# A change to a kernel

A Trainium2 kernel in raw Bass. Each change is traced through the code before it is run; then its result is given, and at the end why.

## The inputs

From the reference program:

~~~python
kernel_name = 'mk_adaln_ffn_d4_seqx_r8_6ba9fa'
~~~

The reference program's inputs, by name, type and shape:

~~~text
x: float32 [64, 32, 128]
cond_8: float32 [64, 8]
L0_cond_weight: float32 [8, 128, 128]
L0_cond_mask: float32 [128, 128]
L0_cond_bias: float32 [128]
L0_ffn_Wg: float32 [8, 128]
L0_ffn_ln_scale: float32 [8, 128]
L0_ffn_ln_bias: float32 [8, 128]
L0_ffn_W1: float32 [8, 128, 32]
L0_ffn_b1: float32 [8, 32]
L0_ffn_W2: float32 [8, 32, 128]
L0_ffn_b2: float32 [8, 128]
L1_cond_skill_gate: float32 [8, 128, 512]
L1_cond_skill_up: float32 [8, 128, 512]
L1_cond_skill_down: float32 [8, 512, 128]
L1_cond_shared_gate: float32 [128, 512]
L1_cond_shared_up: float32 [128, 512]
L1_cond_shared_down: float32 [512, 128]
L1_ffn_gate_w: float32 [128, 32]
L1_ffn_shared_gate_w: float32 [128, 256]
L1_ffn_shared_up_w: float32 [128, 256]
L1_ffn_shared_down_w: float32 [256, 128]
L1_ffn_routed_gate_w: float32 [32, 128, 256]
L1_ffn_routed_up_w: float32 [32, 128, 256]
L1_ffn_routed_down_w: float32 [32, 256, 128]
L2_cond_W_base: float32 [128, 128]
L2_cond_b_base: float32 [128]
L2_cond_As: float32 [8, 16, 128]
L2_cond_Bs: float32 [8, 128, 16]
L2_ffn_weight: float32 [128, 128]
L2_ffn_ln_gamma: float32 [128]
L2_ffn_ln_beta: float32 [128]
L3_cond_W_up: float32 [8, 256, 128]
L3_cond_b_up: float32 [8, 256]
L3_cond_W_gate: float32 [8, 256, 128]
L3_cond_b_gate: float32 [8, 256]
L3_cond_W_down: float32 [8, 128, 256]
L3_cond_b_down: float32 [8, 128]
L3_ffn_k0: bool [256, 512]
L3_ffn_k1: bool [512, 512]
L3_ffn_k2: bool [512, 128]
L3_ffn_s0: float32 []
L3_ffn_s1: float32 []
L3_ffn_s2: float32 []
~~~

## The kernel

This version passes the check below. Parts that the changes do not touch are left out, as marked.

~~~python
from contextlib import ExitStack
import numpy as np
import concourse.bass as bass
from concourse import mybir
F32 = mybir.dt.float32
F32R = mybir.dt.float32r
BF16 = mybir.dt.bfloat16
I32 = mybir.dt.int32
U8 = mybir.dt.uint8
ALU = mybir.AluOpType
ENGINE = mybir.EngineType
ACT = mybir.ActivationFunctionType
AX_X = mybir.AxisListType.X
P = 128
NSEQ, SEQ = 64, 32
NTOK = NSEQ * SEQ
NT = NTOK // P
SPT = P // SEQ
CH = 512
NC = NTOK // CH
TPC = CH // P
E = 8
H0 = 32
I1 = 512
EF, IF = 32, 256
# ... lines 26 to 28 left out
def worst_groups(rows, experts, size):
    return (rows + experts * (size - 1)) // size
G1 = worst_groups(2 * NSEQ, E, SPT)
G3 = worst_groups(NSEQ, E, SPT)
GF = NT + EF - 1
# ... lines 34 to 37 left out
AHEAD = 4
RING1, RINGF, RING3, RINGX = 6, 12, 8, 4
MAGIC = 1.5 * 2.0 ** 23
B1, BF = I1 // P, IF // P
EARLY = NC // 2
UNIT_G1 = NC * B1
UNIT_FS = UNIT_G1 + G1
UNIT_FR = UNIT_FS + EARLY * BF
UNIT_FT = UNIT_FR + GF
UNIT_G3 = UNIT_FT + (NC - EARLY) * BF
SINK_G1 = NC
SINK_FS = SINK_G1 + G1
SINK_FR = SINK_FS + EARLY
SINK_FT = SINK_FR + GF
HALF = (P - 1) / 2
def f32_constants():
    p = np.arange(P)[:, None]
    q = np.arange(P)[None, :]
    return {
        "ident": (p == q),
        "ones": np.ones((P, P)),
        "rank_up": np.repeat(np.arange(E)[None, :] == p, R2, 1),
        "place": np.tile(np.arange(SPT * G1)[None, :], (P, 1)),
        "spill": np.tile(NTOK + SEQ * (np.arange(SPT * G1)[None, :] % (2 * SPT)), (P, 1)),
        "group": np.tile(np.arange(max(G1, GF, G3))[None, :], (P, 1)),
        "steps_seq": np.tile(SPT * np.arange(NSEQ // SPT)[None, :], (P, 1)),
        "rev": np.tile(EF - np.arange(EF)[None, :], (P, 1)),
        "lane": p,
        "lane_less": p - MAGIC,
        "iota_mid": np.tile(np.arange(P)[None, :] - HALF, (P, 1)),
# ... lines 68 to 72 left out
def bf16_constants():
    p = np.arange(P)[:, None]
    q = np.arange(P)[None, :]
    return {
        "ident": (p == q),
        "before": (p < q),
        "not_before": -1.0 * (p >= q),
        "ones": np.ones((P, P)),
        "index": p,
        "spread": np.repeat(np.arange(E)[None, :] == p, H0, 1),
    }
def packed(parts, dtype):
    at, where = 0, {}
    for name, a in parts.items():
        where[name] = (at, a.shape[1])
        at += a.shape[1]
    return np.ascontiguousarray(np.concatenate([np.asarray(a, np.float32) for a in parts.values()], 1)).astype(dtype), where
def constants():
    return packed(f32_constants(), np.float32), packed(bf16_constants(), mybir.dt.np(BF16))
class Steps:
    def __init__(self, sem):
        self.sem, self.n = sem, 0
    def __call__(self, instruction):
        instruction.then_inc(self.sem, 1)
        self.n += 1
        return self.n
class Signals(dict):
    def __init__(self, nc, ctx):
        super().__init__()
        self.nc, self.ctx = nc, ctx
    def __missing__(self, name):
        self[name] = self.ctx.enter_context(self.nc.semaphore(name))
        return self[name]
def at_least(e, sem, value):
    if value > 0:
        e.wait_ge(sem, value)
def bc(ap, n):
    return ap.unsqueeze(2).broadcast_to([ap.shape[0], ap.shape[1], n])
def bm(ap, m):
    return ap.unsqueeze(1).broadcast_to([ap.shape[0], m, ap.shape[1]])
def split(ap, m):
    return ap.rearrange("p (m n) -> p m n", m=m)
def tiles_of(ap):
    return ap.rearrange("(t p) d -> p t d", p=P)
def rows_of(ap):
    return ap.rearrange("e p n -> (e p) n")
def block(b):
    return slice(b * P, (b + 1) * P)
def chunk(c):
    return slice(c * CH, (c + 1) * CH)
def run(chain):
    for _ in chain:
        pass
def interleave(chains):
    now = 0
    while chains:
        chains = [(at, c) for at, c in chains if now < at or next(c, run) is not run]
        now += 1
class Core:
    pass
def start(nc, ctx, A, out, where32, where16):
    core = Core()
    core.nc, core.ctx, core.A, core.out = nc, ctx, A, out
    core.where32, core.where16 = where32, where16
    core.S = Signals(nc, ctx)
    memory(core)
    return core
def memory(core):
# ... lines 141 to 143 left out
    core.ctx.enter_context(nc.sbuf_tensor("arena", [P, (nc.sbuf_bytes_remaining - 128) // 4], F32))
    size_of = {F32: 4, F32R: 4, BF16: 2, I32: 4, U8: 1}
    top = [base]
    def put(name, shape, dt=F32, at=top):
        tensor = nc.alloc_sbuf_tensor_at(name, shape, dt, offset=at[0])
        at[0] += -(-int(np.prod(shape[1:])) * size_of[dt] // 32) * 32
        return tensor
    core.cst = put("cst", [P, sum(n for _, n in core.where32.values())])
    core.csb = put("csb", [P, sum(n for _, n in core.where16.values())], BF16)
    core.xT = put("xT", [P, NTOK])
    core.mixT = put("mixT", [P, NTOK + 2 * P])
    core.small = put("small", [P, 2048])
    core.scratch = put("scratch", [P, 1088])
    core.ints = put("ints", [P, 1024], I32)
    core.hotb1 = put("hotb1", [P, E], BF16)
    core.hotb3 = put("hotb3", [P, E], BF16)
    core.at1 = put("at1", [P, SPT * G1], BF16)
    core.at3 = put("at3", [P, SPT * G3], BF16)
    core.xg = put("xg", [P, RINGX, P])
    core.gated = put("gated", [P, 2, I1])
    core.hid = put("hid", [P, 3, I1])
    core.compared = put("compared", [P, NT * EF])
    core.hotF = put("hotF", [P, NT * EF], BF16)
    core.upto = put("upto", [P, (2 + EF) * NT], BF16)
    core.shared1 = put("shared1", [P, W1C])
    core.sharedF = put("sharedF", [P, W1F])
    core.adaT = put("adaT", [P, P])
    core.wbT = put("wbT", [P, P])
    core.adbT = put("adbT", [P, P])
    core.bb2 = put("bb2", [3, 3 * P])
    core.bb2p = put("bb2p", [3, 3 * P], BF16)
    core.bb2r = put("bb2r", [3, P], BF16)
    core.lng2 = put("lng2", [P, 2])
    core.wraw = put("wraw", [P, P])
    core.wq = put("wq", [P, P])
    core.s3 = put("s3", [P, 3])
    core.w3 = put("w3", [P, RING3, W3C])
    ring, feed = top[0], top[0] + RING1 * W1C * 4
    core.w1 = put("w1", [P, RING1, W1C])
    core.wf = put("wf", [P, RINGF, W1F], at=[ring])
    core.bhi = put("bhi", [P, 2, 4 * CH], F32R, at=[ring])
    core.blo = put("blo", [P, 2, 4 * CH], F32R, at=[ring + 8 * CH * 4])
    assert max(16 * CH * 4, RINGF * W1F * 4) <= RING1 * W1C * 4
    at = [feed]
    core.l0w = put("l0w", [P, (E + 1) * P], at=at)
    core.maskT = core.l0w[:, E * P:]
    core.cond_all = put("cond_all", [P, E * NSEQ], at=at)
    core.scaled = put("scaled", [P, 2, E, CH], at=at)
    core.l0p = put("l0p", [P, L0P], at=at)
    core.w10, core.w20 = core.l0p[:, 0:E * H0], split(core.l0p[:, E * H0:E * H0 + 2 * P], 2)
    core.lnsT, core.wg0, core.b10, core.l0b = (core.l0p[:, L0P - b:L0P - a] for a, b in (
        (E + 3, 3 * E + 3), (3, E + 3), (1, 3), (0, 1)))
    core.b10s = put("b10s", [P, 2], at=at)
    core.w10s = put("w10s", [P, E * H0], at=at)
    core.w10b = put("w10b", [P, E * H0], at=at)
    core.b20 = put("b20", [E, 3 * P], at=at)
    core.b20p = put("b20p", [E, 3 * P], BF16, at=at)
    core.oh0 = put("oh0", [P, NT * E], BF16, at=at)
    core.ohT = put("ohT", [E, NTOK], BF16, at=at)
    core.gated0 = put("gated0", [P, 2, CH], at=at)
    core.h0 = put("h0", [P, 2, 2, CH], at=at)
    core.yT = put("yT", [P, NTOK], at=at)
    core.xhat = put("xhat", [P, NT, P], at=at)
    assert at[0] <= end, (at[0], end)
    at = [feed]
    core.mix_rows = put("mix_rows", [P, NT, P], at=at)
    core.sorted_rows = put("sorted_rows", [P, NT, P], at=at)
    core.sortedT = put("sortedT", [P, NTOK], at=at)
    core.routed = put("routed", [P, NTOK], at=at)
    there = [at[0]]
    core.lanes_hot = put("lanes_hot", [P, NT, P], BF16, at=there)
    core.tiles_hot = put("tiles_hot", [P, NT, 2 * NT], BF16, at=there)
    core.rows2 = put("rows2", [P, NT, P], at=at)
    assert there[0] <= at[0]
    core.xn = put("xn", [P, NTOK], at=at)
    core.hsT = put("hsT", [P, NC, CH], at=at)
    core.kraw = put("kraw", [P, 2 * F3 + 4 * F3 + 4 * P], U8, at=at)
    core.kf = put("kf", [P, 2 * F3], at=at)
    core.diag = split(core.kf[:, :], 2)
    core.w3a = put("w3a", [P, F3], F32R, at=at)
    core.w3b = put("w3b", [P, 4 * F3], F32R, at=at)
    core.w3d = put("w3d", [P, 4 * P], F32R, at=at)
    assert at[0] <= end, (at[0], end)
    at = [feed]
    core.ahi = put("ahi", [P, 2, 4 * CH], F32R, at=at)
    core.alo = put("alo", [P, 2, 4 * CH], F32R, at=at)
    core.uhi = put("uhi", [P, NTOK], F32R, at=at)
    core.ulo = put("ulo", [P, NTOK], F32R, at=at)
    core.uT = core.mixT
    core.x_out = split(core.mixT[:, 0:NTOK], NT)
    core.bank = [core.ctx.enter_context(nc.psum_tensor(f"bank{i}", [P, CH], F32)) for i in range(8)]
    core.small_at = core.ints_at = 0
    def dram(name, n):
        return nc.dram_tensor(name, [n, P], F32).ap()
    core.mix_dram = dram("mix_dram", NTOK)
    core.routed_dram = dram("routed_dram", NTOK)
    small_tiles(core)
def c32(core, name, rows=P):
    at, n = core.where32[name]
    return core.cst[0:rows, at:at + n]
def c16(core, name, rows=P):
    at, n = core.where16[name]
    return core.csb[0:rows, at:at + n]
def some(core, n):
    core.small_at += n
    assert core.small_at <= core.small.shape[1], core.small_at
    return core.small[:, core.small_at - n:core.small_at]
def some_ints(core, n):
    at = core.ints_at
    core.ints_at += -(-n // 4) * 4
    assert core.ints_at <= core.ints.shape[1], core.ints_at
    return core.ints[:, at:at + n]
def small_tiles(core):
    core.cond2, core.condT, core.gate_w, core.halves = some(core, E), some(core, NSEQ), some(core, EF), some(core, NT)
    core.minus1, core.ex, core.warm = some(core, 1), some(core, E), some(core, 1)
    core.wpair, core.hpair, core.hfirst = some(core, 1), some(core, E), some(core, E)
    core.wones, core.atf = core.scratch[:, 0:P], core.scratch[:, P:P + SPT * G1]
    core.route1, core.route3 = Core(), Core()
    for r, groups in ((core.route1, G1), (core.route3, G3)):
        r.groups = groups
        r.hot, r.hotb, r.at = ((core.hpair, core.hotb1, core.at1) if r is core.route1 else
                               (core.hfirst, core.hotb3, core.at3))
        r.upto, r.place = some(core, E), some(core, 1)
        r.src, r.dst, r.first = some_ints(core, SPT * groups), some_ints(core, SPT * groups), some_ints(core, groups)
    core.scale1 = some(core, SPT * G1)
    core.var = [some(core, TPC) for _ in range(2 * NC)]
    core.rstd = [some(core, TPC) for _ in range(2 * NC)]
    core.stats0, core.best0, core.stats2 = some(core, 6 * NT), some(core, NT), some(core, 6 * NT)
    core.bestF, core.score = some(core, NT), some(core, NT)
    core.sourceF, core.firstF, core.tileF = some_ints(core, NT), some_ints(core, GF), some_ints(core, GF)
    core.ofpair, core.begunF = some(core, 2 * P)[0:EF, :], some(core, GF)[0:EF, :]
    core.maskF = some(core, GF)
    core.absw, core.wx, core.top2, core.top_row = some(core, 1), some(core, NSEQ), some(core, 1), some(core, 1)
    core.beta, core.most, core.least = some(core, 1), some(core, 1), some(core, 1)
    core.last_scale = some(core, 1)
def entries(core, engine, table, first, n, most):
    return core.nc.values_load_multi_w_load_instructions(
        table[0:1, first:first + n], engines=(engine,), min_val=0, max_val=most,
        skip_runtime_bounds_check_because="the routing makes these entries with minima and maxima")[1]
def uses(slot, n, ring):
    return (n - slot + ring - 1) // ring
def pair_ring(core, p):
    k = p % RINGF
    return (core.S[f"got_w1_{k}"], uses(k, G1, RING1)) if k < RING1 else (core.S[f"got_wf_{k}"], 0)
def rounds_of(c):
    return 2 + E // 2 * (c + 1)
LAYER1_ROUND = 2 + E // 2 * NC
def sync_program(core, e):
    A, S = core.A, core.S
    e.dma_start(core.xT[:, chunk(0)], A["xT"][:, chunk(0)]).then_inc(S["got_xT0"], 16)
    e.dma_start(core.cond_all[:, :], A["cond_all"].partition_broadcast(P)).then_inc(S["got_cond_all"], 16)
    e.dma_start(core.cond2[0:NSEQ, :], A["cond"]).then_inc(S["got_cond"], 16)
    e.dma_start(core.cond2[NSEQ:P, :], A["cond"]).then_inc(S["got_cond"], 16)
    e.dma_start(core.xT[:, chunk(2)], A["xT"][:, chunk(2)]).then_inc(S["got_xT2"], 16)
    e.dma_start(core.cst[:, :], A["cst"]).then_inc(S["got_cst"], 16)
    e.dma_start(core.shared1[:, :], A["w1c"][0]).then_inc(S["got_shared1"], 16)
    for to, of in ((core.adaT[:, :], A["adaT"]), (core.wbT[:, :], A["wbT"]), (core.adbT[:, :], A["adbT"]),
                   (core.bb2[:, 0:P], A["bb2"].partition_broadcast(3)), (core.lng2[:, :], A["lng2"]), (core.wraw[:, :], A["wraw"])):
# ... lines 302 to 309 left out
        row, = entries(core, ENGINE.SP, core.route1.first, g, 1, E * P)
# ... lines 311 to 318 left out
    for c in range(NC):
        e.wait_ge(S["mix_rows"], c + 1)
        e.dma_start(tiles_of(core.mix_dram[c * CH:(c + 1) * CH]), core.mix_rows[:, c * TPC:(c + 1) * TPC, :]).then_inc(S["kept_mix"], 16)
    e.wait_ge(S["firstF"], 1)
    e.wait_ge(S["down"], UNIT_FS)
# ... lines 324 to 328 left out
        row, = entries(core, ENGINE.SP, core.firstF, p, 1, EF * P)
# ... lines 330 to 332 left out
    for c in range(NC):
        e.dma_start(core.rows2[:, c * TPC:(c + 1) * TPC, :], tiles_of(core.routed_dram[c * CH:(c + 1) * CH])).then_inc(S[f"back_{c}"], 16)
    for i in range(RING3, G3):
        e.wait_ge(S[f"sink3_{i % 2}"], (i - RING3) // 2 + 1)
# ... lines 337 to 341 left out
def sync_third(core, e, i):
    row, = entries(core, ENGINE.SP, core.route3.first, i, 1, (E - 1) * P)
    e.dma_start(core.w3[:, i % RING3, :], rows_of(core.A["w3c"])[bass.ds(row, P), :]).then_inc(core.S[f"got_w3_{i % RING3}"], 16)
def gpsimd_program(core, e):
    S = core.S
# ... lines 347 to 377 left out
def gpsimd_power(core, e, n):
    e.wait_ge(core.S["var"], n + 1)
    e.tensor_tensor(core.rstd[n], core.var[n], core.halves[:, 0:TPC], ALU.pow).then_inc(core.S["rstd"], 1)
def gpsimd_columns(core, e, r, g):
    for s, at in enumerate(entries(core, ENGINE.Pool, r.src, SPT * g, SPT, NTOK - SEQ)):
        made = e.tensor_copy(core.xg[:, g % RINGX, s * SEQ:(s + 1) * SEQ], core.xT[:, bass.ds(at, SEQ)])
    made.then_inc(core.S["xg"], 1)
def tensor_program(core, e):
    interleave([(2, tensor_maps(core, e)), (1, tensor_routing(core, e)),
                *((rounds_of(c), tensor_layer0(core, e, c)) for c in range(NC)),
                (LAYER1_ROUND, tensor_mixture1(core, e))])
    tensor_ffn1(core, e)
    tensor_layer2(core, e)
    tensor_mixture3(core, e)
    tensor_ffn3(core, e)
def transposes(core, e, k, of):
    for t in range(TPC):
        last = e.transpose(core.bank[k][:, block(t)], of(t), c32(core, "ident"))
    return last
def tensor_maps(core, e):
    S, bank = core.S, core.bank
# ... lines 399 to 411 left out
def tensor_routing(core, e):
# ... lines 413 to 415 left out
    for nth, r in ((1, core.route1), (2, core.route3)):
        W = SPT * r.groups
# ... lines 418 to 424 left out
        e.wait_ge(S["route_hot"], nth)
        e.matmul(b[:, 0:E], c16(core, "before"), r.hotb[:, :], start=True, stop=True)
        e.matmul(b[:, E:2 * E], c16(core, "ones"), r.hotb[:, :], start=True, stop=True).then_inc(S["route_ranks"], 1)
        yield
        yield
        e.wait_ge(S["route_at"], nth)
        e.matmul(b[0:1, 0:W], c16(core, "index"), r.at[:, :], start=True, stop=True)
        made = e.matmul(b[0:1, 160:160 + W], c16(core, "ones")[:, 0:1], r.at[:, :], start=True, stop=True)
        if nth == 1:
            made = e.matmul(b[:, 320:320 + W], core.wones, core.atf, start=True, stop=True)
        made.then_inc(S["route_pairs"], 1)
        yield
        yield
    e.wait_ge(S["route_read"], 2)
    e.wait_ge(S["got_kept"], 32)
    e.matmul(b[:, 0:NSEQ], c32(core, "rank_up", E), core.condT[0:E, :], start=True, stop=True)
    yield
    yield
    e.wait_ge(S["absw"], 1)
    e.matmul(b[:, NSEQ:NSEQ + 1], c32(core, "ones"), core.absw, start=True, stop=True).then_inc(S["prepared2"], 1)
def tensor_layer0(core, e, c):
    S, bank = core.S, core.bank
# ... lines 447 to 450 left out
    if c == 0:
        e.wait_ge(S["w10b"], 1)
        e.wait_ge(S["got_cst"], 16)
        for h in range(2):
            made = e.matmul(bank[6][:, h:h + 1], core.w10b[:, block(h)], c32(core, "ones")[:, 0:1], start=True, stop=True)
        made.then_inc(S["b10_shift"], 1)
    e.wait_ge(S["yT"], c + 1)
# ... lines 458 to 461 left out
    for t in range(TPC):
        made = e.matmul(bank[b2][:, t * E:(t + 1) * E], core.yT[:, tile[t]], core.wg0, start=True, stop=True)
    made.then_inc(S["logits0"], 1)
    at_least(e, S["x1"], c - 1)
# ... lines 466 to 470 left out
    e.wait_ge(S["hot0"], c + 1)
    half = bank[b2][0:E, 0:CH // 2].bitcast(BF16)
    for t in range(TPC):
        j = c * TPC + t
        made = e.transpose(half[:, block(t)], core.oh0[:, j * E:(j + 1) * E], c16(core, "ident"))
    made.then_inc(S["oh_turned"], 1)
    e.wait_ge(S["xhat"], c + 1)
# ... lines 478 to 483 left out
    for h, k, k2 in ((0, b0, b2), (1, b3, b1)):
# ... lines 485 to 489 left out
        elif c == 3:
            yield
            e.wait_ge(S["gelu0"], 2 * c + 1)
        e.matmul(bank[k][:, :], core.w10s[:, block(h)], core.yT[:, chunk(c)], start=True, stop=True).then_inc(S["up0"], 1)
        e.wait_ge(S["ohT"], c + 1)
        e.matmul(bank[k2][:, :], core.csb[0:E, spread + h * P:spread + (h + 1) * P], core.ohT[:, chunk(c)],
                 start=True, stop=True).then_inc(S["spread0"], 1)
    yield
    e.wait_ge(S["b20p"], 1)
    e.wait_ge(S["h0"], 2 * c + 2)
    to = bank[b1][:, :]
    for h in range(2):
        e.matmul(to, core.w20[:, h, :], core.h0[:, i, h, :], start=h == 0, stop=False)
    for n in range(3):
        made = e.matmul(to, core.b20p[:, block(n)], core.ohT[:, chunk(c)], start=False, stop=n == 2)
    made.then_inc(S["out0"], 1)
def tensor_first(core, e, n, w, width, xT, wide):
    S, bank = core.S, core.bank
    if wide:
        g, u, at = n % 2, 2 + n % 2, 0
    else:
        g = u = n % 4
        at = width
    for b in range(width // P):
        e.matmul(bank[g][:, block(b)], w[:, block(b)], xT, start=True, stop=True)
    for b in range(width // P):
        made = e.matmul(bank[u][:, at + b * P:at + (b + 1) * P], w[:, width + b * P:width + (b + 1) * P], xT, start=True, stop=True)
    made.then_inc(S["gu"], 1)
def tensor_first_shared(core, e, n, w, b, width, xT):
    S, bank = core.S, core.bank
    e.matmul(bank[n % 2][:, :], w[:, block(b)], xT, start=True, stop=True)
    e.matmul(bank[2 + n % 2][:, :], w[:, width + b * P:width + (b + 1) * P], xT, start=True, stop=True).then_inc(S["gu"], 1)
def tensor_mixture1(core, e):
    S, bank = core.S, core.bank
    def first_products(n):
        if n == 0:
            e.wait_ge(S["got_shared1"], 16)
            e.wait_ge(S["h0"], 5)
        elif n == 1:
            e.wait_ge(S["x1"], 3)
        at_least(e, S["hid"], n - 1)
        if n < UNIT_G1:
            c, b = divmod(n, B1)
            e.wait_ge(S["x1"], c + 1)
            tensor_first_shared(core, e, n, core.shared1, b, I1, core.xT[:, chunk(c)])
        else:
            g = n - UNIT_G1
            e.wait_ge(S[f"got_w1_{g % RING1}"], 16 * (g // RING1 + 1))
            e.wait_ge(S["xg"], g + 1)
            tensor_first(core, e, n, core.w1[:, g % RING1, :], I1, core.xg[:, g % RINGX, :], True)
    def second_products(n):
        e.wait_ge(S["hid"], n + 1)
        if n < UNIT_G1:
            c, b = divmod(n, B1)
            if b == 0:
                if c == 0:
                    e.wait_ge(S["yT"], 4)
                elif c == 1:
                    e.wait_ge(S["x1"], 4)
                at_least(e, S["sink"], c - 1)
            e.matmul(bank[4 + c % 2][:, :], core.shared1[:, 2 * I1 + b * P:2 * I1 + (b + 1) * P], core.hid[:, n % 3, :],
                     start=b == 0, stop=b == B1 - 1).then_inc(S["down"], 1)
        else:
            g = n - UNIT_G1
            s = SINK_G1 + g
            e.wait_ge(S["sink"], s - 1)
            for b in range(B1):
                made = e.matmul(bank[4 + s % 2][:, 0:P], core.w1[:, g % RING1, 2 * I1 + b * P:2 * I1 + (b + 1) * P],
                                core.hid[:, n % 3, block(b)], start=b == 0, stop=b == B1 - 1)
            made.then_inc(S["down"], 1)
    for n in range(UNIT_FS + 2):
        if n < UNIT_FS:
            first_products(n)
        if 1 <= n <= UNIT_G1:
            second_products(n - 1)
        elif n >= UNIT_G1 + 2:
            second_products(n - 2)
        yield
def tensor_ffn1(core, e):
    S, bank = core.S, core.bank
    def shared_first(n, c, b):
        e.wait_ge(S["hid"], n - 1)
        if n == UNIT_FS:
            e.wait_ge(S["got_sharedF"], 16)
        tensor_first_shared(core, e, n, core.sharedF, b, IF, core.mixT[:, chunk(c)])
    def shared_second(n, s, b):
        if b == 0:
            e.wait_ge(S["sink"], s - 1)
        e.wait_ge(S["hid"], n + 1)
        e.matmul(bank[4 + s % 2][:, :], core.sharedF[:, 2 * IF + b * P:2 * IF + (b + 1) * P], core.hid[:, n % 3, :],
                 start=b == 0, stop=b == BF - 1).then_inc(S["down"], 1)
    core.tensor_shared_first, core.tensor_shared_second = shared_first, shared_second
    def first_products(m):
        shared_first(UNIT_FS + m, *divmod(m, BF))
    def second_products(m):
        c, b = divmod(m, BF)
        shared_second(UNIT_FS + m, SINK_FS + c, b)
    def turn_mixture(c):
        if c == 0:
            e.wait_ge(S["prepared2_read"], 1)
        at_least(e, S["mix_rows"], c)
        transposes(core, e, 7, lambda t: core.mixT[:, block(c * TPC + t)]).then_inc(S["mix_turned"], 1)
    e.wait_ge(S["sink"], SINK_FS)
    for j in range(NT):
        made = e.matmul(split(bank[6][:, :], EF)[:, :, j], core.mixT[:, block(j)], core.gate_w, start=True, stop=True)
    made.then_inc(S["logitsF"], 1)
    first_products(0)
    turn_mixture(0)
    first_products(1)
    e.wait_ge(S["uptoF"], 1)
    for k in range(3):
        e.matmul(bank[5][0:EF, k:k + 1], split(core.upto[:, (2 - k) * NT:(2 - k + EF) * NT], EF)[:, :, NT - 1],
                 c16(core, "ones")[:, 0:1], start=True, stop=True)
    e.matmul(bank[6][:, :], c16(core, "not_before"), core.hotF[:, :], start=True, stop=False)
    e.matmul(bank[6][:, :], c16(core, "ones"), core.upto[:, 2 * NT:], start=False, stop=True).then_inc(S["rankedF"], 1)
    turn_mixture(1)
    second_products(0)
    turn_mixture(2)
    first_products(2)
    turn_mixture(3)
    for j in range(NT):
        if j % (NT // 2) == 0:
            e.wait_ge(S["lanes_hot"], 1 + j // (NT // 2))
        made = e.matmul(bank[6][:, 0:2 * NT], core.lanes_hot[:, j, :], core.tiles_hot[:, j, :], start=j == 0, stop=j == NT - 1)
    made.then_inc(S["sourced"], 1)
    e.wait_ge(S["ofpair"], 1)
    for k in range(3):
        made = e.matmul(bank[5][:, 64 * (k + 1):64 * (k + 1) + GF], core.ofpair[:, block(k - 1)] if k else c32(core, "ones", EF),
                        core.begunF, start=True, stop=True)
    made.then_inc(S["pairs"], 1)
    second_products(1)
    first_products(3)
    e.wait_ge(S["pairs_read"], 1)
    second_products(2)
    second_products(3)
    def turn(t):
        if t == 0:
            e.wait_ge(S["sourceF"], 1)
        elif t == 1:
            e.wait_ge(S["mix_rows"], NC)
        e.wait_ge(S[f"got_sorted_{t % 8}"], 16 * (t // 8 + 1))
        at_least(e, S["sortedT"], t - 1)
        e.transpose(bank[6 + t % 2][:, 0:P], core.sorted_rows[:, t, :], c32(core, "ident")).then_inc(S["sorted_turned"], 1)
    def first_pair(p):
        n = UNIT_FR + p
        got, earlier = pair_ring(core, p)
        e.wait_ge(got, 16 * (earlier + p // RINGF + 1))
        e.wait_ge(S["hid"], n - 1 if p < 2 else n - 3)
        e.wait_ge(S["sortedT"], min(p + 1, NT))
        at, = entries(core, ENGINE.PE, core.tileF, p, 1, NTOK - P)
        tensor_first(core, e, n, core.wf[:, p % RINGF, :], IF, core.sortedT[:, bass.ds(at, P)], False)
    def second_pair(p):
        n, s = UNIT_FR + p, SINK_FR + p
        e.wait_ge(S["sink"], s - 1)
        e.wait_ge(S["hid"], n + 1)
        for b in range(BF):
            made = e.matmul(bank[4 + s % 2][:, 0:P], core.hid[:, n % 3, block(b)], core.wf[:, p % RINGF, 2 * IF + b * P:2 * IF + (b + 1) * P],
                            start=b == 0, stop=b == BF - 1)
        made.then_inc(S["down"], 1)
    turn(0)
    turn(1)
    for p in range(GF + 2):
        if p + 2 < NT:
            turn(p + 2)
        if p < GF:
            first_pair(p)
        if 0 <= p - 2 < GF:
            second_pair(p - 2)
BANKS2 = ((6, 7), (1, 3), (0, 2), (4, 5))
def tensor_layer2(core, e):
    S, bank = core.S, core.bank
    def first_products(m):
        core.tensor_shared_first(UNIT_FT + m, EARLY + m // BF, m % BF)
    def second_products(m):
        core.tensor_shared_second(UNIT_FT + m, SINK_FT + m // BF, m % BF)
    def turn_back(c):
        if c == 0:
            e.wait_ge(S["sortedT"], NT)
        elif c == 1:
            e.wait_ge(S["hid"], UNIT_FT + 3)
        elif c == 2:
            e.wait_ge(S["hid"], UNIT_FT + 4)
        else:
            e.wait_ge(S["sink"], SINK_FT + NC - EARLY)
        e.wait_ge(S[f"back_{c}"], 16)
        transposes(core, e, BANKS2[c][0], lambda t: core.rows2[:, c * TPC + t, :]).then_inc(S["back_turned"], 1)
    def lower(c):
        e.wait_ge(S["x2"], c + 1)
        e.matmul(bank[BANKS2[c][1]][:, :], core.adaT[:, :], core.xT[:, chunk(c)], start=True, stop=True).then_inc(S["lowered"], 1)
    def adapt(c):
        to = bank[BANKS2[c][0]]
        if c == 0:
            e.wait_ge(S["centred"], 1)
        e.matmul(split(to[:, :], TPC), c16(core, "ones")[0:3, :], bm(core.bb2r[:, :], TPC), start=True, stop=False)
        for t in range(TPC):
            e.matmul(to[:, block(t)], core.xT[:, block(c * TPC + t)], core.wbT[:, :], start=False, stop=False)
        e.wait_ge(S["hsT"], c + 1)
        for t in range(TPC):
            made = e.matmul(to[:, block(t)], core.hsT[:, c, block(t)], core.adbT[:, :], start=False, stop=t == TPC - 1)
        made.then_inc(S["adapted"], 1)
    def turn_normed(c):
        e.wait_ge(S["rows2"], c + 1)
        e.wait_ge(S["diag"], c + 1)
        for t in range(TPC):
            made = e.matmul(bank[BANKS2[c][1]][:, block(t)], core.rows2[:, c * TPC + t, :], core.diag[:, c % 2, block(t)],
                            start=True, stop=True)
        made.then_inc(S["norm_turned"], 1)
    def keep_clock(n):
        for _ in range(n):
            e.matmul(bank[7][:, :], c16(core, "ones"), core.csb[:, 0:CH], start=True, stop=True)
    first_products(0)
    first_products(1)
    second_products(0)
    first_products(2)
    second_products(1)
    turn_back(0)
    turn_back(1)
    first_products(3)
    lower(0)
    lower(1)
    second_products(2)
    adapt(0)
    second_products(3)
    turn_back(2)
    adapt(1)
    lower(2)
    turn_back(3)
    turn_normed(0)
    adapt(2)
    lower(3)
    turn_normed(1)
    adapt(3)
    turn_normed(2)
    e.wait_ge(S["xnT"], 1)
    keep_clock(8)
    turn_normed(3)
    keep_clock(7)
    e.wait_ge(S["top2"], 1)
    e.transpose(bank[6][0:1, 0:P], core.top2, c32(core, "ident")).then_inc(S["top_turned"], 1)
    keep_clock(2)
    e.wait_ge(S["top_row"], 1)
    e.matmul(bank[6][:, 0:1], c32(core, "ones")[0:1, :], core.top_row[0:1, :], start=True, stop=True).then_inc(S["top_spread"], 1)
    keep_clock(3)
    for c in range(NC):
        if c == 0:
            e.wait_ge(S["wq"], 1)
        e.wait_ge(S["clipped"], c + 1)
        e.matmul(bank[c][:, :], core.wq[:, :], core.xn[:, chunk(c)], start=True, stop=True).then_inc(S["quantised"], 1)
def tensor_mixture3(core, e):
    S, bank = core.S, core.bank
    def first_products(i):
        n = UNIT_G3 + i
        if i == 0:
            e.wait_ge(S["x3"], NC)
        e.wait_ge(S["hid"], n - 3)
        e.wait_ge(S[f"got_w3_{i % RING3}"], 16 * (i // RING3 + 1))
        e.wait_ge(S["xg"], G1 + i + 1)
        tensor_first(core, e, n, core.w3[:, i % RING3, :], I3, core.xg[:, i % RINGX, :], False)
    def second_products(i):
        n = UNIT_G3 + i
        at_least(e, S[f"sink3_{i % 2}"], i // 2 - 1)
        e.wait_ge(S["hid"], n + 1)
        for b in range(I3 // P):
            made = e.matmul(bank[4 + i % 4][:, 0:P], core.w3[:, i % RING3, 2 * I3 + b * P:2 * I3 + (b + 1) * P],
                            core.hid[:, n % 3, block(b)], start=b == 0, stop=b == I3 // P - 1)
        made.then_inc(S["down"], 1)
    for i in range(G3 + 2):
        if i < G3:
            first_products(i)
        if 0 <= i - 2 < G3:
            second_products(i - 2)
def ffn3_order():
    for f in range(4):
        yield "first", 0, f
    for c in range(NC):
        for f in range(4):
            yield "second", c, f
            for g in ((0, 1), (2,), (3,), ())[f]:
                if c + 1 < NC:
                    yield "first", c + 1, g
            if c and f == 0:
                yield "third", c - 1, 0
            if c and f == 1:
                yield "turn", c - 1, 0
    yield "third", NC - 1, 0
    yield "turn", NC - 1, 0
PLACE3 = {step: n + 1 for n, step in enumerate(s for s in ffn3_order() if s[0] in ("first", "second"))}
def tensor_ffn3(core, e):
    S, bank = core.S, core.bank
    for what, c, f in ffn3_order():
        if what == "third":
            at_least(e, S["turned4"], c - 1)
            e.wait_ge(S["evicted3"], PLACE3["second", c, 3])
            for x in range(8):
                f, half = divmod(x, 2)
                made = e.matmul(bank[6 + c % 2][:, :], core.w3d[:, block(f)], (core.bhi, core.blo)[half][:, c % 2, chunk(f)],
                                start=x == 0, stop=x == 7)
            made.then_inc(S["third3"], 1)
            continue
        if what == "turn":
            e.wait_ge(S["x4"], c + 1)
            transposes(core, e, 6 + c % 2, lambda t: core.xT[:, block(c * TPC + t)]).then_inc(S["x4_turned"], 1)
            continue
        n = PLACE3[what, c, f]
        k = n % 6
        at_least(e, S["evicted3"], n - 6)
        if what == "first":
            if c == 0 and f == 0:
                e.wait_ge(S["signs"], 1)
            e.wait_ge(S["u_low"], c + 1)
            for x in range(2):
                made = e.matmul(bank[k][:, :], core.w3a[:, block(f)], (core.uhi, core.ulo)[x][:, chunk(c)], start=x == 0, stop=x == 1)
        else:
            e.wait_ge(S["evicted3"], PLACE3["first", c, 3])
            for x in range(8):
                b, half = divmod(x, 2)
                made = e.matmul(bank[k][:, :], core.w3b[:, b * F3 + f * P:b * F3 + (f + 1) * P],
                                (core.ahi, core.alo)[half][:, c % 2, chunk(b)], start=x == 0, stop=x == 7)
        made.then_inc(S["made3"], 1)
def scalar_program(core, e):
    A, S = core.A, core.S
    e.dma_start(core.l0w[:, :], A["l0w"]).then_inc(S["got_l0w"], 16)
    e.dma_start(core.l0p[:, :], A["l0p"]).then_inc(S["got_l0p"], 16)
    e.dma_start(core.xT[:, chunk(1)], A["xT"][:, chunk(1)]).then_inc(S["got_xT1"], 16)
    e.dma_start(core.xT[:, chunk(3)], A["xT"][:, chunk(3)]).then_inc(S["got_xT3"], 16)
    e.dma_start(core.b20[:, 0:P], A["b20"]).then_inc(S["got_b20"], 16)
    e.dma_start(core.csb[:, :], A["csb"]).then_inc(S["got_csb"], 16)
    e.dma_start(core.condT[0:E, :], A["condT"]).then_inc(S["got_kept"], 16)
    e.dma_start(core.gate_w, A["gate_w"]).then_inc(S["got_kept"], 16)
    interleave([(2, scalar_maps(core, e)), (1, scalar_routing(core, e)),
                *((rounds_of(c), scalar_layer0(core, e, c)) for c in range(NC)),
                (LAYER1_ROUND, scalar_mixture1(core, e))])
    scalar_ffn1(core, e)
    scalar_layer2(core, e)
    scalar_mixture3(core, e)
    scalar_ffn3(core, e)
def scalar_maps(core, e):
    S = core.S
    for c in range(NC):
        for _ in range(E // 2 - 1):
            yield
        if c == 0:
            e.wait_ge(S["got_l0p"], 16)
        e.wait_ge(S["mapped"], c + 1)
        e.activation(core.yT[:, chunk(c)], core.bank[4 * (c % 2)][:, :], ACT.Identity, bias=core.l0b[:, 0:1],
                     scale=1.0).then_inc(S["yT"], 1)
        yield
def scalar_routing(core, e):
    S = core.S
    for _ in range(10):
        yield
    e.wait_ge(S["got_cond"], 32)
    e.wait_ge(S["minus1"], 1)
    e.activation(core.ex, core.cond2, ACT.Exp, bias=core.minus1, scale=1.0).then_inc(S["ex"], 1)
def scalar_layer0(core, e, c):
    S, bank = core.S, core.bank
    i = c % 2
    b0, b1, b2, b3 = (4 * i + k for k in range(4))
    yield
    yield
    e.wait_ge(S["oh_turned"], c + 1)
    e.activation(core.ohT[:, chunk(c)], bank[b2][0:E, 0:CH // 2].bitcast(BF16), ACT.Copy).then_inc(S["ohT"], 1)
    e.wait_ge(S["xhat_turned"], c + 1)
    e.activation(core.yT[:, chunk(c)], bank[b3][:, :], ACT.Copy).then_inc(S["xh_turned"], 1)
    yield
    for h, k in ((0, b0 if c < 3 else b3), (1, b3)):
        if c == 0 and h == 0:
            e.wait_ge(S["b10s"], 1)
        if c == 3 and h == 1:
            yield
        at_least(e, S["h0"], 2 * c + h - 1)
        e.wait_ge(S["up0"], 2 * c + h + 1)
        e.activation(core.gated0[:, h, :], bank[k][:, :], ACT.Gelu, bias=core.b10s[:, h:h + 1], scale=1.0).then_inc(S["gelu0"], 1)
    yield
def scalar_gate(core, e, n, width, func, k):
    S = core.S
    at_least(e, S["hid"], n - 1)
    e.wait_ge(S["gu"], n + 1)
    e.activation(core.gated[:, n % 2, 0:width], core.bank[k][:, 0:width], func).then_inc(S["gated"], 1)
def scalar_mixture1(core, e):
    for n in range(UNIT_FS):
        scalar_gate(core, e, n, CH, ACT.Gelu_apprx_tanh, n % 2)
        yield
def scalar_ffn1(core, e):
    S, bank = core.S, core.bank
    def rows_of_mixture(c):
        e.wait_ge(S["mix_turned"], c + 1)
        if c == 0:
            e.wait_ge(S["score"], 1)
        for t in range(TPC):
            j = c * TPC + t
            made = e.activation(core.mix_rows[:, j, :], bank[7][:, block(t)], ACT.Copy, scale=core.score[:, j:j + 1])
        made.then_inc(S["mix_rows"], 1)
    e.activation(core.warm, c32(core, "ones")[:, 0:1], ACT.Sigmoid).then_inc(S["warm"], 1)
    e.wait_ge(S["bestF"], 1)
    e.activation(core.score, core.bestF, ACT.Sigmoid).then_inc(S["score"], 1)
    e.wait_ge(S["warm"], 1)
    e.activation(core.warm, c32(core, "ones")[:, 0:1], ACT.Silu)
    def gate(m):
        scalar_gate(core, e, UNIT_FS + m, CH, ACT.Silu, (UNIT_FS + m) % 2)
    gate(0)
    rows_of_mixture(0)
    gate(1)
    rows_of_mixture(1)
    rows_of_mixture(2)
    gate(2)
    rows_of_mixture(3)
    gate(3)
    def tile(t):
        e.wait_ge(S["sorted_turned"], t + 1)
        e.activation(core.sortedT[:, block(t)], bank[6 + t % 2][:, 0:P], ACT.Copy).then_inc(S["sortedT"], 1)
# ... lines 901 to 906 left out
def scalar_layer2(core, e):
    S, bank = core.S, core.bank
    for n in range(UNIT_FT, UNIT_G3):
        scalar_gate(core, e, n, CH, ACT.Silu, n % 2)
    def rows(c):
        e.wait_ge(S["stats2"], c + 1)
        e.activation(core.rows2[:, c * TPC:(c + 1) * TPC, :], split(bank[BANKS2[c][0]][:, :], TPC), ACT.Copy).then_inc(S["rows2"], 1)
    def columns(c):
        e.wait_ge(S["norm_turned"], c + 1)
        e.activation(core.xn[:, chunk(c)], bank[BANKS2[c][1]][:, :], ACT.Identity, bias=core.lng2[:, 1:2],
                     scale=core.lng2[:, 0:1]).then_inc(S["xnT"], 1)
# ... lines 918 to 926 left out
    S, bank = core.S, core.bank
    def gate(i):
        n = UNIT_G3 + i
        e.wait_ge(S["hid"], n - 1)
        e.wait_ge(S["gu"], n + 1)
        for b in range(I3 // P):
            made = e.activation(core.gated[:, n % 2, block(b)], bank[n % 4][:, block(b)], ACT.Silu,
                                bias=core.w3[:, i % RING3, 3 * I3 + b:3 * I3 + b + 1], scale=1.0)
        made.then_inc(S["gated"], 1)
    def sink(i):
        n = UNIT_G3 + i
        if i == 0:
            e.wait_ge(S["route_dst"], 2)
        at = entries(core, ENGINE.Activation, core.route3.dst, SPT * i, SPT, NTOK + 2 * P - SEQ)
        e.wait_ge(S["down"], n + 1)
        at_least(e, S["sink3_0"], i // 2)
        for q in range(SPT):
            made = e.activation(core.uT[:, bass.ds(at[q], SEQ)], bank[4 + i % 4][:, q * SEQ:(q + 1) * SEQ], ACT.Identity,
                                bias=core.w3[:, i % RING3, W3C - 1:W3C], scale=1.0)
        made.then_inc(S["sink3_0"], 1)
# ... lines 947 to 952 left out
    S, bank = core.S, core.bank
    def high_half(c):
        if c == 0:
            e.wait_ge(S["sink3_0"], (G3 + 1) // 2)
            e.wait_ge(S["sink3_1"], G3 // 2)
        e.activation(core.uhi[:, chunk(c)], core.uT[:, chunk(c)], ACT.Copy).then_inc(S["u_high"], 1)
# ... lines 959 to 978 left out
def vector_program(core, e):
    step = Steps(core.S["vector_steps"])
    interleave([(0, vector_scalings(core, e)), (1, vector_routing(core, e, step)),
                *((rounds_of(c), vector_layer0(core, e, step, c)) for c in range(NC)),
                (LAYER1_ROUND, vector_mixture1(core, e, step)), (LAYER1_ROUND + 30, vector_signs(core, e, step))])
    vector_ffn1(core, e, step)
    vector_layer2(core, e, step)
    vector_mixture3(core, e, step)
    vector_ffn3(core, e)
def first_max(core, e, step, logits, m, n, best, tmp, hot, done=None):
# ... lines 989 to 1023 left out
def variance(core, e, step, stats, n, index, eps):
    v = stats.rearrange("p (j k) -> p k j", k=6)
    apart, var = some(core, n), core.var[index]
    b = step(e.tensor_tensor(apart, v[:, 1, :], v[:, 4, :], ALU.subtract))
    c = step(e.tensor_tensor(var, v[:, 2, :], v[:, 5, :], ALU.add))
    e.wait_ge(step.sem, b)
    b = step(e.tensor_tensor(apart, apart, apart, ALU.mult))
    e.wait_ge(step.sem, c)
    c = step(e.tensor_scalar(var, var, 1.0 / P, eps, ALU.mult, ALU.add))
    e.wait_ge(step.sem, c)
    e.scalar_tensor_tensor(var, apart, 0.25, var, ALU.mult, ALU.add).then_inc(core.S["var"], 1)
def bf16_parts(e, step, x, parts, rest, done):
    n = x.shape[-1]
    s = step(e.tensor_copy(parts[:, 0:n], x))
    e.wait_ge(step.sem, s)
    s = step(e.tensor_tensor(rest[:, 0:n], x, parts[:, 0:n], ALU.subtract))
    e.wait_ge(step.sem, s)
    s = step(e.tensor_copy(parts[:, n:2 * n], rest[:, 0:n]))
    e.wait_ge(step.sem, s)
    s = step(e.tensor_tensor(rest[:, n:2 * n], rest[:, 0:n], parts[:, n:2 * n], ALU.subtract))
    e.wait_ge(step.sem, s)
    e.tensor_copy(parts[:, 2 * n:3 * n], rest[:, n:2 * n]).then_inc(done, 1)
def vector_scalings(core, e):
    S, nseq = core.S, CH // SEQ
    for c in range(NC):
        for g in range(E):
# ... lines 1050 to 1056 left out
            if g == 0:
                e.wait_ge(S[f"got_xT{c}"], 16)
                at_least(e, S["mapped"], c - 1)
            e.tensor_tensor(split(core.scaled[:, c % 2, g, :], nseq), split(core.xT[:, chunk(c)], nseq),
                            bc(core.cond_all[:, g * NSEQ + c * nseq:g * NSEQ + (c + 1) * nseq], SEQ), ALU.mult).then_inc(S["scaled"], 1)
            if g % 2:
# ... lines 1063 to 1085 left out
    t1, t2, w, scaled, both = some(core, E), some(core, E), some(core, 2), some(core, 2), some(core, 1)
# ... lines 1087 to 1113 left out
def vector_route(core, e, step, nth, r):
    S, groups, b = core.S, r.groups, core.bank[7]
    W = SPT * groups
# ... lines 1117 to 1129 left out
    e.wait_ge(step.sem, s)
    s = step(e.tensor_tensor_scan(r.upto, c32(core, "ones")[:, 0:E], ngroups, 0.0, ALU.mult, ALU.add))
    e.wait_ge(step.sem, s)
    s = step(e.tensor_tensor(start, r.upto, ngroups, ALU.subtract))
# ... lines 1134 to 1143 left out
    else:
        step(e.tensor_scalar(core.wones, c32(core, "ones"), core.wpair, None, ALU.mult))
    yield
    e.wait_ge(step.sem, s)
# ... lines 1148 to 1176 left out
def vector_routing(core, e, step):
    yield from vector_choose(core, e, step)
    yield from vector_route(core, e, step, 1, core.route1)
    for _ in range(6):
        yield
    yield from vector_route(core, e, step, 2, core.route3)
    yield from vector_prepare2(core, e, step)
def vector_prepare2(core, e, step):
    S, b = core.S, core.bank[7]
    inv = some(core, 1)
    e.wait_ge(S["got_w2"], 16 * 6)
    e.tensor_reduce(core.absw, core.wraw[:, :], AX_X, ALU.add, apply_absolute_value=True).then_inc(S["absw"], 1)
    yield
    yield
# ... lines 1191 to 1223 left out
def vector_layer0(core, e, step, c):
    S, bank = core.S, core.bank
    i = c % 2
    b0, b1, b2, b3 = (4 * i + k for k in range(4))
    tiles = range(c * TPC, (c + 1) * TPC)
# ... lines 1229 to 1258 left out
    e.wait_ge(S["out0"], c + 1)
    e.tensor_tensor(core.xT[:, chunk(c)], core.xT[:, chunk(c)], bank[b1][:, :], ALU.add).then_inc(S["x1"], 1)
def vector_hidden(core, e, n, width, up):
    S = core.S
    at_least(e, S["down"], n - 2)
    e.wait_ge(S["gated"], n + 1)
    e.tensor_tensor(core.hid[:, n % 3, 0:width], core.gated[:, n % 2, 0:width], up, ALU.mult).then_inc(S["hid"], 1)
def vector_mixture1(core, e, step):
    S, bank, r = core.S, core.bank, core.route1
    def sink_chunk(c):
        e.wait_ge(S["down"], B1 * (c + 1))
        e.tensor_copy(core.mixT[:, chunk(c)], bank[4 + c % 2][:, :]).then_inc(S["sink"], 1)
    def sink_group(g):
        s = SINK_G1 + g
        if g == 0:
            e.wait_ge(S["route_dst"], 1)
        at = entries(core, ENGINE.DVE, r.dst, SPT * g, SPT, NTOK + 2 * P - SEQ)
        e.wait_ge(S["down"], UNIT_G1 + g + 1)
        e.wait_ge(S["sink"], s)
        for q in range(SPT):
            slot = SPT * g + q
            to = core.mixT[:, bass.ds(at[q], SEQ)]
            made = e.scalar_tensor_tensor(to, bank[4 + s % 2][:, q * SEQ:(q + 1) * SEQ], core.scale1[:, slot:slot + 1], to, ALU.mult, ALU.add)
        made.then_inc(S["sink"], 1)
    e.memset(core.mixT[:, NTOK:], 0.0)
    for n in range(UNIT_FS + 2):
        if n < UNIT_FS:
            vector_hidden(core, e, n, CH, bank[2 + n % 2][:, :])
        if n >= UNIT_G1 + 2:
            sink_group(n - 2 - UNIT_G1)
# ... lines 1289 to 1291 left out
def vector_ffn1(core, e, step):
    S, bank = core.S, core.bank
    HT, hot = NT // 2, split(core.hotF[:, :], EF)
    def hidden(n):
        vector_hidden(core, e, n, CH, bank[2 + n % 2][:, :])
    def sink_chunk(n, s, c):
        e.wait_ge(S["down"], n + 1)
        e.tensor_tensor(core.xT[:, chunk(c)], core.xT[:, chunk(c)], bank[4 + s % 2][:, :], ALU.add).then_inc(S["sink"], 1)
    core.vector_hidden, core.vector_sink_chunk = hidden, sink_chunk
    logits, tmp, top = split(bank[6][:, :], EF), split(core.compared[:, :], EF), some(core, NT)
# ... lines 1302 to 1336 left out
    columns, of_expert, pair = some(core, 3)[0:EF, :], some(core, 2)[0:EF, :], some(core, 1)[0:EF, :]
# ... lines 1338 to 1342 left out
    for k in range(2):
        step(e.tensor_scalar(core.ofpair[:, block(k)], c32(core, "ones", EF), of_expert[:, 1 - k:2 - k], None, ALU.mult))
    e.wait_ge(step.sem, s)
    s = step(e.tensor_scalar(pair, pair, 1.0 / P, MAGIC, ALU.mult, ALU.add))
# ... lines 1347 to 1370 left out
    def sink_pair(p):
        n, s = UNIT_FR + p, SINK_FR + p
        if p == 0:
            e.wait_ge(S["routed_zero"], 1)
            e.wait_ge(S["pairs_read"], 1)
        at, = entries(core, ENGINE.DVE, core.tileF, p, 1, NTOK - P)
        to = core.routed[:, bass.ds(at, P)]
        e.wait_ge(S["down"], n + 1)
        e.wait_ge(S["sink"], s)
        e.scalar_tensor_tensor(to, bank[4 + s % 2][:, 0:P], core.maskF[:, p:p + 1], to, ALU.mult, ALU.add).then_inc(S["sink"], 1)
# ... lines 1381 to 1386 left out
def vector_layer2(core, e, step):
    S, bank = core.S, core.bank
    peak, nseq = some(core, NC), CH // SEQ
    def hidden(m):
        core.vector_hidden(UNIT_FT + m)
    def sink_chunk(m):
        core.vector_sink_chunk(UNIT_FT + BF * m + BF - 1, SINK_FT + m, EARLY + m)
    def routed(c):
        e.wait_ge(S["back_turned"], c + 1)
        e.wait_ge(S["sink"], SINK_FS + c + 1 if c < EARLY else SINK_FT + c - EARLY + 1)
        e.tensor_tensor(core.xT[:, chunk(c)], core.xT[:, chunk(c)], bank[BANKS2[c][0]][:, :], ALU.add).then_inc(S["x2"], 1)
    def lowered(c):
        if c == 0:
            e.wait_ge(S["prepared2_read"], 1)
        e.wait_ge(S["lowered"], c + 1)
        e.tensor_tensor(split(core.hsT[:, c, :], nseq), split(bank[BANKS2[c][1]][:, :], nseq),
                        bc(core.wx[:, c * nseq:(c + 1) * nseq], SEQ), ALU.mult).then_inc(S["hsT"], 1)
    def spread(c):
        e.wait_ge(S["adapted"], c + 1)
        for t in range(TPC):
            j = c * TPC + t
            made = e.bn_stats(core.stats2[:, 6 * j:6 * j + 6], bank[BANKS2[c][0]][:, block(t)])
        made.then_inc(S["stats2"], 1)
        e.wait_ge(S["stats2"], c + 1)
        variance(core, e, step, core.stats2[:, 6 * c * TPC:6 * (c + 1) * TPC], TPC, NC + c, 1e-3)
    def diagonals(c):
        e.wait_ge(S["rstd"], NC + c + 1)
        at_least(e, S["norm_turned"], c - 1)
        e.tensor_tensor(split(core.diag[:, c % 2, :], TPC), bm(c32(core, "ident"), TPC), bc(core.rstd[NC + c], P),
                        ALU.mult).then_inc(S["diag"], 1)
    def highest(c):
        e.wait_ge(S["xnT"], c + 1)
        step(e.tensor_reduce(peak[:, c:c + 1], core.xn[:, chunk(c)], AX_X, ALU.max, apply_absolute_value=True))
    hidden(0)
    hidden(1)
# ... lines 1422 to 1455 left out
    def clipped(c):
        part = core.xn[:, chunk(c)]
        e.tensor_scalar(part, part, core.most, core.least, ALU.min, ALU.max).then_inc(S["clipped"], 1)
    def added(c):
        e.wait_ge(S["quantised"], c + 1)
        e.scalar_tensor_tensor(core.xT[:, chunk(c)], bank[c][:, :], core.beta, core.xT[:, chunk(c)], ALU.mult, ALU.add).then_inc(S["x3"], 1)
    clipped(0)
    for c in range(NC):
# ... lines 1464 to 1497 left out
    def hidden(i):
        n = UNIT_G3 + i
        e.wait_ge(S["down"], n - 2)
        e.wait_ge(S["gated"], n + 1)
        for b in range(I3 // P):
            made = e.scalar_tensor_tensor(core.hid[:, n % 3, block(b)], bank[n % 4][:, I3 + b * P:I3 + (b + 1) * P],
                                          core.w3[:, i % RING3, 3 * I3 + 2 + b:3 * I3 + 3 + b], core.gated[:, n % 2, block(b)],
                                          ALU.add, ALU.mult)
        made.then_inc(S["hid"], 1)
    def sink(i):
        n = UNIT_G3 + i
        at = entries(core, ENGINE.DVE, core.route3.dst, SPT * i, SPT, NTOK + 2 * P - SEQ)
        e.wait_ge(S["down"], n + 1)
        at_least(e, S["sink3_1"], i // 2)
        for q in range(SPT):
            made = e.tensor_scalar(core.uT[:, bass.ds(at[q], SEQ)], bank[4 + i % 4][:, q * SEQ:(q + 1) * SEQ],
                                   core.w3[:, i % RING3, W3C - 1:W3C], None, ALU.add)
        made.then_inc(S["sink3_1"], 1)
# ... lines 1516 to 1520 left out
def vector_ffn3(core, e):
    S, bank = core.S, core.bank
    def low_half(c):
        e.wait_ge(S["u_high"], c + 1)
        e.tensor_tensor(core.ulo[:, chunk(c)], core.uT[:, chunk(c)], core.uhi[:, chunk(c)].bitcast(F32),
                        ALU.subtract).then_inc(S["u_low"], 1)
    low_half(0)
    for what, c, f in ffn3_order():
# ... lines 1529 to 1532 left out
        if what == "third":
            e.wait_ge(S["third3"], c + 1)
            e.scalar_tensor_tensor(core.xT[:, chunk(c)], bank[6 + c % 2][:, :], core.last_scale, core.xT[:, chunk(c)],
                                   ALU.mult, ALU.add).then_inc(S["x4"], 1)
            continue
# ... lines 1538 to 1542 left out
def build(nc, A, out, where32, where16):
    with ExitStack() as ctx:
        core = start(nc, ctx, A, out, where32, where16)
        with nc.Block() as block:
            block.sync(lambda e: sync_program(core, e))
            block.scalar(lambda e: scalar_program(core, e))
            block.vector(lambda e: vector_program(core, e))
            block.gpsimd(lambda e: gpsimd_program(core, e))
            block.tensor(lambda e: tensor_program(core, e))
def laid_out(x):
    def get(n):
        return np.asarray(x[n])
    def side(blocks):
        a = blocks.reshape(*blocks.shape[:-2], -1, P, blocks.shape[-1])
        return np.moveaxis(a, -3, -2).reshape(*blocks.shape[:-2], P, -1)
    def turned(a):
        return np.swapaxes(a, -1, -2)
    (cst, where32), (csb, where16) = constants()
    tokens = get("x").reshape(NTOK, P)
    cond = get("cond_8")
    arrays = {
        "cst": cst, "csb": csb, "xT": tokens.T, "cond": cond, "condT": cond.T,
        "cond_all": cond.T.reshape(E * NSEQ),
        "l0w": np.concatenate([get("L0_cond_weight").transpose(2, 0, 1).reshape(P, E * P), get("L0_cond_mask").T], 1),
# ... lines 1567 to 1590 left out
def kernel(**inputs):
    import concourse.bacc as bacc
    from concourse.bass_utils import run_bass_kernel_spmd
    arrays, where32, where16 = laid_out(inputs)
    nc = bacc.Bacc("TRN2", target_bir_lowering=False, num_devices=1)
    A = {n: nc.dram_tensor(f"in_{n}", a.shape, mybir.dt.from_np(a.dtype), kind="ExternalInput").ap()
         for n, a in arrays.items()}
    out = nc.dram_tensor("out_x", (NTOK, P), F32, kind="ExternalOutput").ap()
    build(nc, A, out, where32, where16)
    result = run_bass_kernel_spmd(nc, [{f"in_{n}": a for n, a in arrays.items()}], core_ids=[0]).results[0]["out_x"]
    return result.reshape(NSEQ, SEQ, P)
~~~

## The check

Each version is built for the chip and then run in the instruction-level simulator with its race detector on. The run must end, and the outputs must be finite and agree with the reference within bounds. A version can fail by a data race, a semaphore race, a deadlock, NaN or inf, wrong values, a read of memory that it has not written, or a refusal by the build. The simulator fills memory that was never written with NaN and refuses most reads of bytes that still belong to an earlier tile.

## Change 1, to the kernel above

~~~diff
--- before.py
+++ after.py
@@ -697,6 +697,8 @@
     def keep_clock(n):
         for _ in range(n):
             e.matmul(bank[7][:, :], c16(core, "ones"), core.csb[:, 0:CH], start=True, stop=True)
+            e.matmul(bank[7][:, 0:128], core.xT[32:64, 0:128], core.xT[32:64, 0:128], start=True, stop=True)
+            e.matmul(bank[7][:, 0:128], core.xT[96:128, 0:128], core.xT[96:128, 0:128], start=True, stop=True)
     first_products(0)
     first_products(1)
     second_products(0)
~~~

### Trace

1. The single hunk adds two fp32 matmuls to each trip of `keep_clock` in `tensor_layer2`. Both write `bank[7][:, 0:128]` with `start=True, stop=True`. The first takes `core.xT[32:64, 0:128]` as both operands, the second `core.xT[96:128, 0:128]`. No semaphore is added or removed.

2. Trips. The calls are `keep_clock(8)`, `keep_clock(7)`, `keep_clock(2)` and `keep_clock(3)`, 20 trips in all. Each trip now issues M0 (`ones` by `csb[:, 0:CH]`, K=128, partitions 0-127, into all of bank 7), M1 (K=32 from partition 32) and M2 (K=32 from partition 96). First, middle and last trips have the same operands.

3. Shapes and legality. `lhsT` is [32, 128] and `rhs` is [32, 128], so the output is [128, 128] fp32, 512 bytes per partition, inside one 2 KiB bank. Both operands are F32 in SBUF and start on the same partition. The Trainium skill, "TensorE: Matmul & The Clock Gate", states that the row position follows the operands' start partition and may be 0, 32, 64 or 96. M1 is row tile 32 and M2 is row tile 96, both in that list. The output starts at partition 0 and spans four quadrants. By these rules the operands are legal.

4. Were the bytes read written, and is the read ordered after the writer? `xT[:, chunk(0)]` is loaded by DMA and rewritten several times. Its last printed writer before this point is `routed(0)`, the add with `.then_inc(S["x2"], 1)`. `lower(0)` has `e.wait_ge(S["x2"], c + 1)` on the tensor queue, ahead of every `keep_clock`. Columns 0:128 are written and settled.

5. Can the next writer of `xT[:, 0:128]` overtake the new reads? That writer is `added(0)`, behind `e.wait_ge(S["quantised"], c + 1)`. The increment rides on `e.matmul(bank[c][:, :], core.wq...)`, issued after `keep_clock(3)`. The same tensor page states that matmuls start and end in program order, so `quantised` reaching 1 covers all 40 new reads. Part of `vector_layer2` is left out; the printed lines show no other write to `xT` in this window.

6. Does another engine still use bank 7? `BANKS2[0] = (6, 7)`, so `turn_normed(0)` writes bank 7 and `columns(0)` reads it on ScalarE, ending in `.then_inc(S["xnT"], 1)`. The line `e.wait_ge(S["xnT"], 1)` stands directly before `keep_clock(8)`. The vector read in `lowered(0)` is covered by `e.wait_ge(S["hsT"], c + 1)` in `adapt(0)`. Chunks 1 to 3 use banks (1, 3), (0, 2), (4, 5), and the `top2` work uses bank 6. No printed reader touches bank 7 during the 20 trips.

7. Do the products reach an output? Nothing printed reads them. The next printed writers of bank 7 are `bank[4 + i % 4][:, 0:P]` at i=3 in `tensor_mixture3` and `bank[6 + c % 2]` at c=1 in `tensor_ffn3`. Both open with `start` true, which clears the written-bits and overwrites. The products are sums of 32 finite terms of activations, so neither wrong values nor inf follow.

8. Neighbours on the tensor queue. M1 and M2 are issued back to back, with no `then_inc` on M1 and no wait before M2. They occupy row groups 32-63 and 96-127 of the array. Both write PSUM partitions 0-127, columns 0:128 of bank 7: the same bank, the same four quadrants, the same bytes. Does program order keep them apart? Step 5 relied on order of completion, which does not exclude overlap. Matmuls on different row groups run concurrently, starting about 4 ns apart, according to the tiling part of the tensor page.

9. The Trainium skill, "PSUM — Partial Sum Buffer", states that different row tiles may not access one bank at the same time and that software must synchronise them. It reports that two TensorE writes from different row tiles of one tiling mode into one bank and quadrant raise the collision error at 4 or more fp32 columns. M1 and M2 share the 32-row mode and write 128 columns each. Nothing printed separates them, so the conflict arises on trip 0 of `keep_clock(8)` and repeats on the 19 trips after it.

10. Waits. No wait or increment changes, and every count stays as in the passing code. The extra matmuls only delay `norm_turned`, `top_turned`, `top_spread` and `quantised`; no cycle forms.

11. Weighing. Reads of `xT` are ordered on both sides, and bank 7 is free of other engines. The one fault found is the unsynchronised pair M1 and M2 on bank 7, present on every schedule. A build refusal of the fp32 operand at partition 96 is a lesser possibility that step 3 does not support. The forecast is a PSUM bank conflict, reported as a data race at the first `keep_clock(8)` trip.

Verdict before the run: it fails with a data race (chance of passing: 14 in 100).

### Result

The version failed with a data race.

~~~text
PsumBankConflict: PSUM bank conflict (core 0): PE WRITE(bank7) and the earlier PE WRITE(bank7) both use PSUM bank 7, partitions 0-31, and nothing orders them: the earlier instruction is PE instruction #1097 and engine PE is only synchronized with PE instructions through #1078. PSUM collision: two Tensor Engine matmuls from different row tiles (stationary operands at SBUF partitions 32 and 96, tiling mode 32x128) write the same PSUM bank quadrant (partitions 0-127 and 0-127) without ordering. The PE array runs different row tiles of one tiling mode concurrently; on trn2 this is NRT error 1004 (PSUM_COLLISION) at 4 or more fp32 columns per matmul and silently wrong sums at 1-2 columns.
Prior Instruction I-9208 :  PE Matmult out=[dt.float32@bank7_set:[[512, 128], [1, 128]]] in=[dt.float32@xT_51_set+65536:[[2048, 32], [1, 128]], dt.float32@xT_51_set+65536:[[2048, 32], [1, 128]]] start_tensor_calc=True stop_tensor_calc=True tile_size=(32, 128) tile_position=(32, 0) 
Current Instruction I-9209 :  PE Matmult out=[dt.float32@bank7_set:[[512, 128], [1, 128]]] in=[dt.float32@xT_51_set+196608:[[2048, 32], [1, 128]], dt.float32@xT_51_set+196608:[[2048, 32], [1, 128]]] start_tensor_calc=True stop_tensor_calc=True tile_size=(32, 128) tile_position=(96, 0) 
~~~

## Trying a fix

Steps 8 and 9 found this fault. Message instructions I-9208 and I-9209 are M1 at position (32, 0) and M2 at (96, 0), both on bank 7. Separate banks cure it; bank 1 is drained once `turn_normed(1)` has waited for `rows2` at 2.

~~~diff
--- before.py
+++ after.py
@@ -699,5 +699,5 @@
             e.matmul(bank[7][:, :], c16(core, "ones"), core.csb[:, 0:CH], start=True, stop=True)
             e.matmul(bank[7][:, 0:128], core.xT[32:64, 0:128], core.xT[32:64, 0:128], start=True, stop=True)
-            e.matmul(bank[7][:, 0:128], core.xT[96:128, 0:128], core.xT[96:128, 0:128], start=True, stop=True)
+            e.matmul(bank[1][:, 0:128], core.xT[96:128, 0:128], core.xT[96:128, 0:128], start=True, stop=True)
     first_products(0)
     first_products(1)
~~~

Row tiles 32 and 96 now never share a bank. The readers of bank 1, `spread(1)` and `rows(1)`, finish before `rows2` reaches 2, and the `quantised` product at c=1 overwrites it after the last trip. The full-height products may follow a 32-row one in one bank, as the passing `adapt` already does with its three-row product. The remaining risk is a left-out use of bank 1 during the trips, which is unlikely. Chance of passing: 90 in 100.

The patched version passed the check.

The run confirms the cure: both added products remain, they no longer share a bank with each other, and no wait was added. It was not run on a chip. The change gives up only M2's place in bank 7. Bank 0 would serve too, after `turn_normed(2)` waits for `rows2` at 3. "The readers of bank 1, `spread(1)` and `rows(1)`" omits `routed(1)`, which finishes earlier, before `lower(1)`.

## Why change 1 failed

The rule comes from the Trainium skill, "PSUM — Partial Sum Buffer": different row tiles may not write one bank and quadrant at once, and software must order them. Before the change `keep_clock` held only the 128-row matmul, so no row-tile pair existed.

A chip would be harmed too (not run): 128 fp32 columns is above the threshold of 4, so the collision would end the run with status 1004, although nothing printed reads these products.

The trace in hindsight. Steps 8 and 9 decided it and hold: they separated completion order from overlap. The result settles step 11's doubt, since the build accepted the fp32 operand at partition 96.

Trip 0 is likely; the message names no trip. If #1078 is the matmul of `lower(3)`, reached through the `hsT` wait in `adapt(3)`, then 4 + 9 + 4 matmuls, M0 and M1 make 19, and 1078 + 19 = 1097.

Steps 4 to 6 rested on printed lines only, with the call order of `vector_layer2` and `scalar_layer2` partly left out. The patched version passed, so no second fault was hidden behind the first.

To carry over. When matmuls take operands of at most 64 partitions from different start partitions, check whether two row tiles of one tiling mode write the same PSUM bank and quadrant with no semaphore between them, even if the products are never read. Program order on TensorE does not keep them apart.
